# A change to a kernel

A Trainium2 kernel in Tile. Each change is traced through the code before it is run; then its result is given, and at the end why.

## The inputs

The reference program's inputs, by name, type and shape:

~~~text
x: float32 [3327, 64]
adj: float32 [3327, 3327]
L0_gnn_W1: float32 [64, 64]
L0_gnn_wih1: float32 [192, 64]
L0_gnn_whh1: float32 [192, 64]
L0_gnn_bih1: float32 [192]
L0_gnn_bhh1: float32 [192]
L0_gnn_W2: float32 [64, 64]
L0_gnn_wih2: float32 [192, 64]
L0_gnn_whh2: float32 [192, 64]
L0_gnn_bih2: float32 [192]
L0_gnn_bhh2: float32 [192]
L1_gnn_weight: float32 [64, 64]
L1_gnn_bias: float32 [64]
L2_gnn_W0: float32 [64, 64]
L2_gnn_b0: float32 [64]
L2_gnn_W1: float32 [64, 64]
L2_gnn_b1: float32 [64]
L2_gnn_W2: float32 [64, 64]
L2_gnn_b2: float32 [64]
L3_gnn_W: float32 [2, 128, 64]
~~~

## The kernel

This version passes the check below.

~~~python
from collections import deque
from contextlib import ExitStack
import concourse.bass as bass
import concourse.tile as tile
from concourse import mybir
from concourse.masks import make_identity
from concourse._compat import with_exitstack
F32 = mybir.dt.float32
BF16 = mybir.dt.bfloat16
I16 = mybir.dt.int16
AF = mybir.ActivationFunctionType
ALU = mybir.AluOpType
AX = mybir.AxisListType
N, D = 3327, 64
P = 128
NB = 13
NQ = 2 * NB
HALF = NB * P
NP = 2 * HALF
CH = [(0, 3), (3, 6), (6, 9), (9, 13), (3, 5), (5, 6)]
NC = 4
PARTS = (4, 5)
CWM = 512
GROUPS = [(0, 1), (2, 3)]
GWM = 7 * P
EPS = 1e-5
TWO7 = float(2 ** 7)
TWO27 = float(2 ** 27)
CAP = 100.0
BITS = (CAP - 128.0) * TWO7
W1, IH1, HH1, W2, IH2, HH2 = 0, 1, 4, 7, 8, 11
WL1, WL2, WL3 = 14, 15, 18
NW = 22
BI1, BH1, BI2, BH2, BL1 = 0, 3, 6, 9, 12
NBIAS = 13
PLAIN, RANKED, SQUARED = range(3)
KIND = [PLAIN, PLAIN, RANKED, SQUARED, SQUARED, SQUARED, PLAIN, PLAIN]
COUNT = -1
NBUF = 20
LOAD = 44
PREPARE = 6
MASK = 24
EXPAND = 3
RESERVE = 3
SPECIAL = None
STREAM_US = 0.86
def chunk_of(b):
    return next(c for c, (b0, b1) in enumerate(CH[:NC]) if b0 <= b < b1)
def sources_of(*chunks):
    return [s * NB + b for c in chunks for s in range(2) for b in range(*CH[c])]
def upper(n):
    return slice(n * D, (n + 1) * D)
@with_exitstack
def kernel_body(
    ctx: ExitStack,
    tc: tile.TileContext,
    x: bass.AP,
    adjT: bass.AP,
    weights: bass.AP,
    bias_cols: bass.AP,
    bias_rows: bass.AP,
    out: bass.AP,
):
    nc = tc.nc
    const = ctx.enter_context(tc.tile_pool(name="const", bufs=1))
    feat = ctx.enter_context(tc.tile_pool(name="feat", bufs=2))
    work = ctx.enter_context(tc.tile_pool(name="work", bufs=4))
    psum = ctx.enter_context(tc.tile_pool(name="psum", bufs=1, space=bass.MemoryType.PSUM))
    ET = mybir.EngineType
    ctx.enter_context(tc.manual_schedule(engines={ET.PE, ET.DVE, ET.Activation, ET.Pool, ET.SP}))
    xs = const.tile([P, NB, 2, D], F32, name="xs")
    for g0, g1 in (CH[0], (CH[0][1], NB)):
        nc.sync.dma_start(out=xs[:, g0:g1], in_=x[:, g0:g1])
    slots = [const.tile([P, 2, GWM], F32, name=f"adj{i}") for i in range(NBUF)]
    mhalf = const.tile([P, 8], F32, name="mhalf")
    nc.gpsimd.memset(mhalf, -0.5)
    bd = const.tile([P, 4, P], F32, name="bd")
    cells = const.tile([P, 2, 2, 4, D], F32, name="cells")
    stage = const.tile([P, 7 * D + NBIAS], F32, name="stage")
    w3 = const.tile([P, 2, 2, D], F32, name="w3")
    both = [const.tile([P, 2, (b1 - b0) * P], F32, name=f"both{c}") for c, (b0, b1) in enumerate(CH[:NC])]
    both += [both[1][:, :, (CH[c][0] - CH[1][0]) * P:(CH[c][1] - CH[1][0]) * P] for c in PARTS]
    bcol = const.tile([P, NBIAS], F32, name="bcol")
    brow = const.tile([P, 4, D], F32, name="brow")
    hopcol = const.tile([P, 2], F32, name="hopcol")
    ident = const.tile([P, P], F32, name="ident")
    make_identity(nc, ident)
    tri = const.tile([P, P], BF16, name="tri")
    behind = const.tile([P, NQ - 1 + D], BF16, name="behind")
    bitsb = const.tile([P, 1], F32, name="bitsb")
    totals = [const.tile([P, sum(CH[c][1] - CH[c][0] for c in g) * P], BF16, name=f"totals{i}")
              for i, g in enumerate(GROUPS)]
    lastw = [const.tile([P, sum(CH[c][1] - CH[c][0] for c in g) * P], I16, name=f"lastw{i}")
             for i, g in enumerate(GROUPS)]
    lasty = const.tile([P, 2, 3, D], BF16, name="lasty")
    bsum = const.tile([P, 2, 2], F32, name="bsum")
    nc.gpsimd.memset(behind, 0.0)
    nc.gpsimd.memset(behind[:, 0:NQ], 1.0)
    nc.gpsimd.affine_select(out=behind[:, NQ - 1:NQ], in_=behind[:, NQ - 1:NQ], pattern=[[0, 1]],
                            compare_op=ALU.is_gt, fill=0.0, base=2 - P, channel_multiplier=1)
    def load_cell(cell):
        nc.sync.dma_start(out=stage[upper(0), :7 * D].rearrange("p (w f) -> p w f", f=D),
                          in_=weights[:, (W1, W2)[cell]:(W1, W2)[cell] + 7])
        if cell == 0:
            nc.sync.dma_start(out=stage[upper(0), 7 * D:], in_=bias_cols)
    def unfold_cell(cell):
        n = 3 * D + (NBIAS if cell == 0 else 0)
        i, ps = take()
        for h in range(2):
            nc.tensor.matmul(ps[upper(h), :n], ident[:, :D], stage[:, 4 * D:4 * D + n], start=True, stop=True)
        v = ps[:, :3 * D].rearrange("p (g f) -> p g f", f=D)
        for h in range(2):
            nc.vector.tensor_copy(cells[upper(1 - h), cell, h, 0:3], v[upper(1 - h)])
        if cell == 0:
            nc.vector.tensor_copy(bcol, ps[:, 3 * D:n])
        give(i)
    def fold_cell(cell):
        i, ps = take()
        for n in range(2):
            for h in range(2):
                nc.tensor.matmul(ps[upper(h), upper(n)], stage[:, :D], ident[:, :D], start=True, stop=True)
        tr = work.tile([P, P], F32, name="t2")
        nc.scalar.copy(tr, ps[:, :P])
        give(i)
        yield 1.0
        i, ps = take()
        mm(ps[:, :3 * D], tr, stage[:, D:4 * D])
        v = ps[:, :3 * D].rearrange("p (g f) -> p g f", f=D)
        for h in range(2):
            nc.vector.tensor_copy(cells[upper(h), cell, h, 0:2], v[upper(h), 0:2])
            nc.vector.tensor_copy(cells[upper(h), cell, h, 3], v[upper(h), 2])
        give(i)
    ahead = {}
    rooms = [None, None]
    def ahead_of_cell(c):
        finish(c)
        g = c // 2
        if rooms[g] is None:
            rooms[g] = Mask(sum(width(ch) for ch in GROUPS[g]))
        w0 = (CH[c][0] - CH[GROUPS[g][0]][0]) * P
        ahead[c] = rooms[g].view.rearrange("p s w -> p (s w)").bitcast(F32)[:, w0:w0 + width(c)]
        i, ps = take()
        for s in range(2):
            nc.tensor.matmul(ps[upper(1 - s), :width(c)], cells[:, 0, s, 2, :], both[c][:, s], start=True, stop=True)
        nc.scalar.copy(ahead[c], ps[:, :width(c)])
        give(i)
    def product(i, j):
        n, ps = take()
        mm(ps[:, :P], bd[:, i, :], ident)
        tr = work.tile([P, P], F32, name="t2")
        nc.scalar.copy(tr, ps[:, :P])
        give(n)
        yield 1.0
        n, ps = take()
        mm(ps[:, :P], tr, bd[:, j, :])
        nc.scalar.copy(bd[:, i, :], ps[:, :P])
        give(n)
        yield 1.0
    def fold_hops():
        i, ps = take()
        for n in range(3):
            for h in range(2):
                nc.tensor.matmul(ps[upper(h), n * P:(n + 1) * P], brow[:, n], ident, start=True, stop=True)
        cols = work.tile([P, CWM], F32, name="t2")
        nc.scalar.copy(cols[:, :3 * P], ps[:, :3 * P])
        give(i)
        yield 1.0
        yield from product(2, 3)
        i, ps = take()
        mm(ps[:, :D], cols[:, :P], bd[:, 2, :D])
        mm(ps[:, D:2 * D], bd[:, 3, :], cols[:, P:P + D])
        nc.vector.tensor_copy(brow[:, 0], ps[:, :D])
        nc.vector.tensor_copy(hopcol[:, 0:1], ps[:, D:D + 1])
        nc.vector.tensor_copy(hopcol[:, 1:2], cols[:, 2 * P:2 * P + 1])
        give(i)
        yield 1.0
        yield from product(1, 2)
    def more_constants():
        nc.gpsimd.memset(stage, 0.0)
        nc.gpsimd.memset(cells, 0.0)
        for c in range(NC):
            for h in range(2):
                nc.gpsimd.memset(both[c][upper(h), h], 0.0)
        nc.gpsimd.memset(bd, 0.0)
        yield 5.0
        load_cell(0)
        yield 20.0
        unfold_cell(0)
        yield 1.0
        full = work.tile([P, P], BF16, name="t2")
        nc.gpsimd.memset(full, -TWO7)
        nc.gpsimd.affine_select(out=tri, in_=full, pattern=[[-1, P]], compare_op=ALU.is_gt, fill=0.0,
                                base=0, channel_multiplier=1)
        nc.gpsimd.affine_select(out=tri, in_=tri, pattern=[[-1, P]], compare_op=ALU.not_equal, fill=TWO7 * TWO7,
                                base=0, channel_multiplier=1)
        nc.gpsimd.memset(tri[:, P - 1:P], 0.0)
        nc.gpsimd.memset(bitsb, BITS)
        nc.gpsimd.memset(lasty, 0.0)
        wide = work.tile([P, P], F32, name="t2")
        nc.gpsimd.memset(wide, 0.0)
        for i, (bi, bh) in enumerate(((BI1, BH1), (BI2, BH2))):
            nc.vector.tensor_add(bsum[:, i], bcol[:, bi:bi + 2], bcol[:, bh:bh + 2])
        nc.vector.tensor_scalar(wide[0:D], wide[0:D], bcol[0:D, BL1:BL1 + 1], None, op0=ALU.add)
        yield 3.0
        i, ps = take()
        mm(ps[:, :D], wide, ident[:, :D])
        nc.vector.tensor_copy(brow[:, 3], ps[:, :D])
        give(i)
        yield 1.0
        yield from fold_cell(0)
        for c in range(NC):
            yield 1.0
            ahead_of_cell(c)
        yield 50.0
        load_cell(1)
        yield 20.0
        unfold_cell(1)
        yield from fold_cell(1)
        yield 30.0
        for h in range(2):
            nc.sync.dma_start(out=bd[upper(h), :, upper(h)], in_=weights[:, WL1:WL3])
            for i in range(2):
                nc.sync.dma_start(out=w3[upper(h), :, i], in_=weights[:, WL3 + (h + i) % 2:NW:2])
        yield 5.0
        nc.sync.dma_start(
            out=brow[:, 0:3],
            in_=bass.AP(tensor=bias_rows.tensor, offset=bias_rows.offset, ap=[[0, P], [D, 3], [1, D]]),
        )
        yield 22.0
        yield from fold_hops()
    def blocks(c):
        return CH[c][1] - CH[c][0]
    def width(c):
        return blocks(c) * P
    def mm(out, lhsT, rhs, start=True, stop=True):
        for h in range(2):
            hs = slice(h * D, (h + 1) * D)
            nc.tensor.matmul(out[hs], lhsT[:, hs], rhs, start=start, stop=stop)
    idle_sums, idle_temps = deque(range(4)), deque(range(4, 8))
    banks = [psum.tile([P, CWM], F32, name=f"sum{i}") for i in range(4)]
    banks += [psum.tile([P, CWM], F32, name=f"temp{i}") for i in range(4)]
    released = [0] * 8
    def take(sums=False, either=True):
        either = either and not sums
        pool = idle_sums if sums else idle_temps
        if either and idle_sums and (not pool or released[idle_sums[0]] < released[pool[0]]):
            pool = idle_sums
        for c in list(tasks):
            if not pool and c not in running:
                advance(c)
        i = pool.popleft()
        return i, banks[i]
    def give(i):
        released[i] = max(released) + 1
        (idle_sums if i < 4 else idle_temps).append(i)
    def nodes(c):
        return feat.tile([P, blocks(c), 2, D], F32, name=f"y{c}")
    def flat(t):
        return t.rearrange("p b s d -> p b (s d)")
    def groups(t):
        return t.rearrange("p b s d -> p (b s) d")
    def xchunk(c):
        return xs[:, CH[c][0]:CH[c][1]]
    def view(ps, c):
        return ps[:, :width(c)].rearrange("p (b f) -> p b f", f=P)
    tasks = {}
    running = set()
    def advance(c):
        running.add(c)
        try:
            tasks[c][1] = next(tasks[c][0])
        except StopIteration:
            del tasks[c]
        running.discard(c)
    def begin(c, task):
        finish(c)
        tasks[c] = [task, 0.0]
        advance(c)
    def finish(c):
        while c in tasks:
            advance(c)
    def later_task(us, task):
        yield us
        yield from task
    def spend(us):
        for c in list(tasks):
            if c in tasks and c not in running:
                tasks[c][1] -= us
                if tasks[c][1] <= 0:
                    advance(c)
    y = [[None] * NC for _ in range(8)]
    after = [None] * 8
    sums = {}
    dead = deque(range(NBUF))
    class Tile:
        def __init__(self, q, g, in_place, early=False):
            self.q, self.g, self.in_place, self.early, self.uses = q, g, in_place, early, 0
            self.b0 = CH[GROUPS[g][0]][0]
            self.w = sum(width(c) for c in GROUPS[g])
            self.slot = self.mask = None
            self.squares = set()
        def cols(self, c):
            w0 = (CH[c][0] - self.b0) * P
            return slice(w0, w0 + width(c))
        def load(self):
            self.slot = dead.popleft()
            w0 = self.b0 * P
            nc.sync.dma_start(out=slots[self.slot][:, :, :self.w],
                              in_=adjT[self.q * P:(self.q + 1) * P, :].rearrange(
                                  "p (s w) -> p s w", s=2)[:, :, w0:w0 + self.w])
        def view(self, *c):
            return slots[self.slot][:, :, self.cols(*c) if c else slice(0, self.w)]
        def used(self):
            self.uses -= 1
            if self.uses == 0:
                dead.append(self.slot)
    spare = deque()
    class Mask:
        def __init__(self, w):
            if not spare:
                i = dead.popleft()
                spare.extend([(i, 0), (i, 1)])
            self.at = spare.popleft()
            i, h = self.at
            both = slots[i].bitcast(BF16).rearrange("p s w -> p (s w)")
            self.view = both[:, h * 2 * GWM:h * 2 * GWM + 2 * w].rearrange("p (s w) -> p s w", s=2)
        def free(self):
            i, h = self.at
            if (i, 1 - h) in spare:
                spare.remove((i, 1 - h))
                dead.append(i)
            else:
                spare.append(self.at)
    def square(sq, v, turn):
        if turn % 3 or any(ch in tasks or (2, ch) in sums for ch in range(NC)):
            nc.scalar.activation(sq, v, AF.Square)
        else:
            nc.vector.tensor_tensor(sq, v, v, ALU.mult)
    def prepare(k, c, t):
        if t is SPECIAL:
            return
        kind = KIND[k] if k != COUNT else COUNT
        if kind in (RANKED, COUNT) and t.mask is None:
            make_mask(t, kind)
        if kind == SQUARED and t.in_place and c not in t.squares:
            t.squares.add(c)
            relief["squares"] = True
            square(t.view(c), t.view(c), t.q + c)
    pieces = deque()
    relief = {"squares": False, "pieces": False}
    def make_mask(t, kind):
        t.mask = Mask(t.w)
        rows = P - 1 if kind == RANKED else P
        def piece(half):
            nc.vector.tensor_scalar(t.mask.view[:rows, half], t.view()[:rows, half], 0.0, None, op0=ALU.not_equal)
            if half == 0 and kind == RANKED:
                for ch in GROUPS[t.g]:
                    finish(("count", ch))
                nc.gpsimd.dma_start(out=t.mask.view[P - 1:P], in_=totals[t.g][t.q:t.q + D + 1:D, :])
            if half == 1:
                t.used()
        pieces.extend([(t, 0, piece), (t, 1, piece)])
    def mask_pieces(n=0, t=None):
        while pieces and (n > 0 or any(u is t for u, _, _ in pieces)):
            _, half, piece = pieces.popleft()
            piece(half)
            n -= 1
    def expand(k, c, t):
        if k == COUNT:
            return None
        w = width(c)
        if t is SPECIAL:
            g = c // 2
            w0 = (CH[c][0] - CH[GROUPS[g][0]][0]) * P
            finish(NC + 1 + g)
            return lastw[g][:, w0:w0 + w].bitcast(BF16)
        if KIND[k] == PLAIN or (KIND[k] == SQUARED and t.in_place):
            return t.view(c)
        if KIND[k] == SQUARED:
            room = Mask(t.w)
            wide = room.view.rearrange("p s w -> p (s w)").bitcast(F32)[:, :2 * w].rearrange("p (s w) -> p s w", s=2)
            square(wide, t.view(c), t.q + c)
            squared[k, c, t] = room
            return wide
        wide = work.tile([P, 2, CWM], I16, name="e", bufs=4)[:, :, :w]
        mask_pieces(t=t)
        for s in range(2):
            i, ps = take()
            mm(ps[:, :w], tri, t.mask.view[:, s, t.cols(c)])
            own = chunk_of(t.q % NB) in GROUPS[t.g]
            busy = any((k - 1, ch) in sums for ch in GROUPS[t.g])
            if t.g == 1 and not own and not relief["squares"]:
                on_vector = s and c == GROUPS[1][1]
            elif relief["pieces"]:
                on_vector = s and (t.q + c) % 4
            else:
                on_vector = s and (own if t.g == 0 and (own or busy) else c == GROUPS[t.g][1] or t.g == 1 and not own)
            if on_vector:
                nc.vector.tensor_scalar(wide[:, s], ps[:, :w], BITS, 0.0, op0=ALU.add, op1=ALU.max)
            else:
                nc.scalar.activation(wide[:, s], ps[:, :w], AF.Relu, bias=bitsb)
            give(i)
        spend(STREAM_US * w / CWM * 0.5)
        if c == GROUPS[t.g][1]:
            t.mask.free()
        return wide.bitcast(BF16)
    counts = {}
    squared = {}
    def count(t, first, last):
        mask_pieces(t=t)
        for c in GROUPS[t.g]:
            w = width(c)
            if first:
                counts[c] = take(either=False)
            for s in range(2):
                nc.tensor.matmul(counts[c][1][s * D:(s + 1) * D, :w], behind[:, NQ - 1 - t.q:NQ - 1 - t.q + D],
                                 t.mask.view[:, s, t.cols(c)], start=first, stop=last)
            spend(STREAM_US * w / CWM * 0.25)
            if last:
                begin(("count", c), count_done(c))
        t.mask.free()
    def count_done(c):
        g = c // 2
        w = width(c)
        w0 = (CH[c][0] - CH[GROUPS[g][0]][0]) * P
        i, ps = counts.pop(c)
        yield 0.8
        nc.scalar.copy(totals[g][:, w0:w0 + w], ps[:, :w])
        give(i)
    def last_sources(g):
        w = sum(width(c) for c in GROUPS[g])
        w0 = CH[GROUPS[g][0]][0] * P
        room = Mask(w)
        v = room.view.rearrange("p s w -> p (s w)").bitcast(F32)
        nc.gpsimd.memset(v, 0.0)
        yield 4.0
        rows = adjT.rearrange("(q p) (s n) -> q p s n", p=P, s=2)
        for s in range(2):
            nc.sync.dma_start(out=v[s * D:s * D + NQ], in_=rows[:, P - 1, s, w0:w0 + w])
        yield 12.0
        nc.vector.tensor_scalar(v, v, 0.0, 129.0 * TWO7, op0=ALU.not_equal, op1=ALU.mult)
        for c in GROUPS[g]:
            finish(("count", c))
        yield 1.0
        nc.vector.scalar_tensor_tensor(v, totals[g], -TWO7, v, op0=ALU.mult, op1=ALU.add)
        yield 1.5
        nc.scalar.activation(lastw[g], v, AF.Relu, bias=bitsb)
        room.free()
    def propagate(k, c, t, rhs, first, last):
        if k == COUNT:
            count(t, first, last)
            return
        w = width(c)
        if first:
            sums[k, c] = [take(sums=True) for _ in range(2 if k == 7 and c == PARTS[1] else 1)]
            sums[k, c] = [sums[k, c][0], sums[k, c][-1]]
        acc = sums[k, c]
        if t is SPECIAL:
            for ch in range(NC):
                while y[k][ch] is None:
                    advance(ch)
            terms = [[lasty[:, h, i, :] for h in range(2)] for i in range(3)]
            rhs = [rhs, rhs]
        else:
            s, b = divmod(t.q, NB)
            cs = chunk_of(b)
            if y[k][cs] is None:
                finish(cs)
            terms = [[yk[:, b - CH[cs][0], s, :]] * 2 for yk in (y[k][cs] if KIND[k] == RANKED else [y[k][cs]])]
            rhs = [rhs[:, h, :] for h in range(2)]
            if KIND[k] != RANKED:
                t.used()
            if (k, c, t) in squared:
                squared.pop((k, c, t)).free()
        for n, yq in enumerate(terms):
            for h in range(2):
                nc.tensor.matmul(acc[h][1][h * D:(h + 1) * D, :w], yq[h], rhs[h], start=first and n == 0,
                                 stop=last and n == len(terms) - 1)
        if t is not SPECIAL and t.early and t.mask is None:
            make_mask(t, RANKED)
        spend(STREAM_US * w / CWM * (0.75 if KIND[k] == RANKED else 1.0))
        if last:
            begin(c, after[k](c, sums.pop((k, c))))
    units = []
    def put(k, c, t):
        units.append((k, c, t))
        if k == COUNT or KIND[k] != RANKED or c == GROUPS[t.g][0]:
            t.uses += 1
    class Counting:
        def __init__(self, g, lag):
            self.g, self.lag, self.waiting = g, lag, deque()
        def add(self, t):
            self.waiting.append(t)
            if len(self.waiting) > self.lag:
                self.next()
        def next(self):
            put(COUNT, self.g, self.waiting.popleft())
        def rest(self):
            while self.waiting:
                self.next()
    def alone(g, k, sweep, lag=None, parts=False):
        tiles = [Tile(q, g, KIND[k] == SQUARED) for q in sources_of(*range(NC))]
        counting = Counting(g, lag)
        chunks = (GROUPS[g][0], *PARTS) if parts else GROUPS[g]
        for t in tiles[:NQ - sweep]:
            for c in chunks:
                put(k, c, t)
            if lag is not None:
                counting.add(t)
        for c in chunks:
            for t in tiles[NQ - sweep:]:
                put(k, c, t)
                if lag is not None and c == GROUPS[g][0]:
                    counting.add(t)
        counting.rest()
    def joint(g, k, sweep, later, keep, lag=None):
        a, b = GROUPS[g]
        in_place = KIND[k] != PLAIN and KIND[k + 1] == SQUARED
        early = (KIND[k], KIND[k + 1]) == (PLAIN, RANKED)
        waiting = deque()
        counting = Counting(g, lag)
        def both(t):
            for c in (a, b):
                put(k, c, t)
            if lag is not None:
                counting.add(t)
        def second(n):
            for _ in range(n):
                if waiting:
                    t = waiting.popleft()
                    for c in (a, b):
                        put(k + 1, c, t)
        for q in sources_of(*GROUPS[1 - g]):
            t = Tile(q, g, in_place, early)
            both(t)
            waiting.append(t)
            if len(waiting) > later:
                second(1)
        own = [[Tile(q, g, in_place, early) for q in sources_of(c)] for c in (a, b)]
        all_own = own[0] + own[1]
        for n, t in enumerate(all_own[:-sweep]):
            both(t)
            second(len(waiting) + n + 1 > later if early else min(2, len(waiting) - keep))
        counting.rest()
        for c in (a, b):
            for t in all_own[-sweep:]:
                put(k, c, t)
                if lag is not None and c == a:
                    counting.add(t)
            if KIND[k] == RANKED:
                units.append((k, c, SPECIAL))
        counting.rest()
        second(len(waiting))
        for t in own[0]:
            for c in (a, b):
                put(k + 1, c, t)
        for c in (a, b):
            for t in own[1]:
                put(k + 1, c, t)
            if KIND[k + 1] == RANKED:
                units.append((k + 1, c, SPECIAL))
    def is_masked(k, c, t):
        return k != COUNT and KIND[k] == RANKED and t is not SPECIAL and not t.early and t.mask is None
    def run():
        total = {}
        for k, c, t in units:
            total[k, c] = total.get((k, c), 0) + 1
        done = {}
        loaded, masked, prepared, expanded = 0, 0, 0, deque()
        for i, (k, c, t) in enumerate(units):
            while loaded < len(units) and loaded < i + LOAD:
                u = units[loaded][2]
                if u is not SPECIAL and u.slot is None:
                    if len(dead) <= RESERVE and loaded > i + EXPAND:
                        break
                    u.load()
                loaded += 1
            while masked < min(loaded, i + MASK):
                if is_masked(*units[masked]):
                    if not spare and len(dead) <= RESERVE + 1:
                        break
                    make_mask(units[masked][2], RANKED)
                masked += 1
            while prepared < min(loaded, i + PREPARE):
                prepare(*units[prepared])
                prepared += 1
            while len(expanded) < min(EXPAND + 1, len(units) - i):
                assert prepared > i + len(expanded)
                expanded.append(expand(*units[i + len(expanded)]))
            relief["pieces"] = False
            if k != 2:
                mask_pieces(1 + len(pieces) // 6)
            elif not (c in GROUPS[0] and (t is SPECIAL or chunk_of(t.q % NB) in GROUPS[0])):
                mask_pieces(1)
            elif all(y[2][ch] is not None for ch in GROUPS[0]):
                relief["pieces"] = t is not SPECIAL
                if i % 2 == 0:
                    mask_pieces(1)
            n = done[k, c] = done.get((k, c), 0) + 1
            propagate(k, c, t, expanded.popleft(), n == 1, n == total[k, c])
    def evacuate(acc, c, busy=False):
        m = work.tile([P, CWM], F32, name="t2")[:, :width(c)]
        if c % 2 or busy:
            nc.scalar.copy(m, acc[0][1][:, :width(c)])
        else:
            nc.vector.tensor_copy(m, acc[0][1][:, :width(c)])
        give(acc[0][0])
        return m
    def dense_to_nodes(ft, w, c):
        i, ps = take()
        v = view(ps, c)
        for b in range(blocks(c)):
            mm(v[:, b, :], ft[:, b * P:(b + 1) * P], bd[:, w - WL1, :])
        return i, v
    def stacked_to_nodes(c, w):
        i, ps = take()
        v = view(ps, c)
        for b in range(blocks(c)):
            for s in range(2):
                for n in range(2):
                    nc.tensor.matmul(v[upper(n), b, upper(s)], both[c][:, s, b * P + n * D:b * P + (n + 1) * D], w(s),
                                     start=True, stop=True)
        return i, v
    def transpose_to_nodes(ft, c):
        i, ps = take()
        v = view(ps, c)
        for b in range(blocks(c)):
            for s in range(2):
                mm(v[:, b, upper(s)], ft[:, b * P:(b + 1) * P], ident[:, upper(1 - s)])
        return i, v
    def transpose_to_features(h, c):
        i, ps = take()
        for b in range(blocks(c)):
            for s in range(2):
                nc.tensor.matmul(ps[upper(1 - s), b * P:(b + 1) * P], h[:, b, s, :], ident, start=True, stop=True)
        for s in range(2):
            nc.scalar.copy(both[c][upper(1 - s), s], ps[upper(1 - s), :width(c)])
        give(i)
    def transpose_on_vector(h, c):
        for s in range(2):
            to = both[c][:, s].rearrange("p (b q n) -> p b q n", q=4, n=32)
            for q in range(4):
                for f in range(2):
                    at = (1 - s) * D + f * 32
                    nc.vector.transpose(to[at:at + 32, :, q], h[q * 32:(q + 1) * 32, :, s, f * 32:(f + 1) * 32])
                if q % 2:
                    yield 1.5
    def sums_to_nodes(acc, c, bias):
        m = work.tile([P, CWM], F32, name="t2")[:, :width(c)]
        nc.scalar.activation(m, acc[0][1][:, :width(c)], AF.Identity, bias=hopcol[:, bias:bias + 1])
        give(acc[0][0])
        yield 0.8
        v = m.rearrange("p (b q n) -> p b q n", q=4, n=32)
        yk = nodes(c)
        for s in range(2):
            for f in range(2):
                at = s * D + f * 32
                for q in range(4):
                    nc.vector.transpose(yk[q * 32:(q + 1) * 32, :, s, f * 32:(f + 1) * 32], v[at:at + 32, :, q])
                yield 1.2
        return yk
    def evacuate_stacked(acc, c):
        nc.scalar.copy(both[c][upper(0), 0], acc[0][1][upper(0), :width(c)])
        nc.vector.tensor_copy(both[c][upper(1), 1], acc[1][1][upper(1), :width(c)])
        for i in {acc[0][0], acc[1][0]}:
            give(i)
    def layernorm_relu(h, c, scale=None, pace=1.0, squares_on_scalar=False):
        n = 2 * blocks(c)
        v = groups(xchunk(c))
        st = work.tile([P, 4, 8], F32, name="st", bufs=4)
        xc = work.tile([P, 8, D], F32, name="t2")
        nc.vector.tensor_reduce(st[:, 0, :n], v, AX.X, ALU.add)
        nc.vector.tensor_scalar(st[:, 1, :n], st[:, 0, :n], 1.0 / D, None, op0=ALU.mult)
        nc.vector.tensor_tensor(xc[:, :n], v, st[:, 1, :n, None].to_broadcast([P, n, D]), ALU.subtract)
        yield 1.5 * pace
        if squares_on_scalar:
            nc.scalar.activation(groups(h), xc[:, :n], AF.Square)
        else:
            nc.vector.tensor_tensor(groups(h), xc[:, :n], xc[:, :n], ALU.mult)
        nc.vector.tensor_reduce(st[:, 2, :n], groups(h), AX.X, ALU.add)
        nc.vector.tensor_scalar(st[:, 2, :n], st[:, 2, :n], 1.0 / D, EPS, op0=ALU.mult, op1=ALU.add)
        yield 1.5 * pace
        nc.gpsimd.tensor_tensor(st[:, 3, :n], st[:, 2, :n], mhalf[:, :n], ALU.pow)
        yield 1.5 * pace
        if scale is not None:
            nc.vector.tensor_scalar(st[:, 3, :n], st[:, 3, :n], scale, None, op0=ALU.mult)
        nc.vector.scalar_tensor_tensor(groups(h), xc[:, :n], 0.0, st[:, 3, :n, None].to_broadcast([P, n, D]),
                                       op0=ALU.max, op1=ALU.mult)
    def residual(v, c, relu=False):
        if relu:
            nc.vector.scalar_tensor_tensor(flat(xchunk(c)), v[1], 0.0, flat(xchunk(c)), op0=ALU.max, op1=ALU.add)
        else:
            nc.vector.tensor_tensor(flat(xchunk(c)), flat(xchunk(c)), v[1], ALU.add)
        give(v[0])
    def add_row(c, i):
        n = 2 * blocks(c)
        nc.vector.tensor_tensor(groups(xchunk(c)), groups(xchunk(c)),
                                brow[:, i:i + 1, :].to_broadcast([P, n, D]), ALU.add)
    def gru(acc, c, bi, bh, cell, pace=1.0):
        w = width(c)
        evacuate_stacked(acc, c)
        yield 0.8 * pace
        at = dead.popleft()
        r, z, d = (slots[at].rearrange("p s w -> p (s w)")[:, i * CWM:i * CWM + w] for i in range(3))
        def gate(g):
            i, ps = take()
            for s in range(2):
                nc.tensor.matmul(ps[upper(1 - s), :w], cells[:, cell, s, g, :], both[c][:, s], start=True, stop=True)
            return i, ps
        for g, v in enumerate((r, z)):
            i, ps = gate(g)
            nc.scalar.activation(v, ps[:, :w], AF.Sigmoid, bias=bsum[:, cell, g:g + 1])
            give(i)
        nh = None if cell == 0 else gate(2)
        ni = gate(3)
        yield 1.0 * pace
        nc.vector.scalar_tensor_tensor(r, ahead[c] if nh is None else nh[1][:, :w], bcol[:, bh + 2:bh + 3], r,
                                       op0=ALU.add, op1=ALU.mult)
        nc.vector.tensor_tensor(r, r, ni[1][:, :w], ALU.add)
        give(ni[0])
        if nh is not None:
            give(nh[0])
        else:
            del ahead[c]
            if not any(ch in ahead for ch in GROUPS[c // 2]):
                rooms[c // 2].free()
        yield 1.0 * pace
        nc.scalar.activation(r, r, AF.Tanh, bias=bcol[:, bi + 2:bi + 3])
        yield 0.8 * pace
        for s in range(2):
            u = upper(1 - s)
            nc.vector.tensor_tensor(d[u], both[c][u, s], r[u], ALU.subtract)
        nc.vector.tensor_tensor(d, d, z, ALU.mult)
        nc.vector.tensor_tensor(d, d, r, ALU.add)
        if cell == 0:
            nc.vector.tensor_scalar(both[c][upper(0), 1], d[upper(0)], 0.0, None, op0=ALU.max)
        yield 2.4 * pace
        if cell == 0:
            nc.scalar.activation(both[c][upper(1), 0], d[upper(1)], AF.Relu)
            yield 1.0 * pace
        return at, d
    def in_three(h, c):
        room = both[c].bitcast(BF16).rearrange("p s w -> p (s w)")[:, :blocks(c) * 2 * 3 * D]
        room = room.rearrange("p (b s i d) -> p b s i d", s=2, i=3, d=D)
        terms = [room[:, :, :, i, :] for i in range(3)]
        for i in range(2):
            yield 0.8
            nc.scalar.copy(terms[i], h)
            yield 0.8
            nc.vector.tensor_tensor(terms[2] if i else h, h, terms[i], ALU.subtract)
        yield 1.5
        b0, b1 = CH[c]
        for s in range(2):
            for k in range(2):
                q = k * D + s * NB
                nc.gpsimd.dma_start(out=lasty[q + b0:q + b1, k], in_=room[P - 1:P, :, s])
        return terms
    def before_0(c):
        h = nodes(c)
        yield from layernorm_relu(h, c)
        y[0][c] = h
        yield 12.0 + 3.0 * c
        transpose_to_features(h, c)
    def after_0(c, acc):
        at, _ = yield from gru(acc, c, BI1, BH1, 0)
        dead.append(at)
        i, v = stacked_to_nodes(c, lambda s: ident[:, upper(1 - s)])
        yield 0.8
        yk = nodes(c)
        nc.vector.tensor_copy(flat(yk), v)
        give(i)
        y[1][c] = yk
    def after_1(c, acc):
        pace = 1.0 if c in GROUPS[0] else 1.2
        at, h2T = yield from gru(acc, c, BI2, BH2, 1, pace)
        v = transpose_to_nodes(h2T, c)
        dead.append(at)
        yield 0.8 * pace
        residual(v, c, relu=True)
        yk = nodes(c)
        yield from layernorm_relu(yk, c, TWO27, 1.2 * pace, squares_on_scalar=c in GROUPS[1])
        y[2][c] = yield from in_three(yk, c)
        yield 80.0 if c in GROUPS[1] else 14.0
        add_row(c, 3)
    def after_2(c, acc):
        m = evacuate(acc, c)
        yield 1.4
        v = dense_to_nodes(m, WL1, c)
        yield 1.2
        residual(v, c)
        yk = nodes(c)
        yield from layernorm_relu(yk, c, squares_on_scalar=c in GROUPS[0])
        y[3][c] = yk
    def after_3(c, acc):
        m = evacuate(acc, c)
        yield 0.8
        v = dense_to_nodes(m, WL2, c)
        yield 0.8
        yk = nodes(c)
        n = 2 * blocks(c)
        nc.vector.tensor_tensor(groups(yk), v[1].rearrange("p b (s d) -> p (b s) d", d=D),
                                brow[:, 0:1, :].to_broadcast([P, n, D]), ALU.add)
        give(v[0])
        y[4][c] = yk
    def after_4(c, acc):
        y[5][c] = yield from sums_to_nodes(acc, c, 0)
    def after_5(c, acc):
        if c in GROUPS[1]:
            yk = yield from sums_to_nodes(acc, c, 1)
            nc.vector.tensor_tensor(flat(xchunk(c)), flat(xchunk(c)), flat(yk), ALU.add)
        else:
            m = work.tile([P, CWM], F32, name="t2")[:, :width(c)]
            nc.scalar.activation(m, acc[0][1][:, :width(c)], AF.Identity, bias=hopcol[:, 1:2])
            give(acc[0][0])
            yield 1.0
            i, ps = take()
            v = view(ps, c)
            for b in range(blocks(c)):
                mm(v[:, b, :], m[:, b * P:(b + 1) * P], ident)
            yield 1.0
            residual((i, v), c)
            yk = nodes(c)
        yield from layernorm_relu(yk, c)
        y[6][c] = yk
        yield 8.0
        yield from transpose_on_vector(yk, c)
    def after_6(c, acc):
        evacuate_stacked(acc, c)
        yield 0.8
        v = stacked_to_nodes(c, lambda s: w3[:, 0, s])
        yk = nodes(c)
        nc.scalar.activation(flat(yk), v[1], AF.Tanh)
        give(v[0])
        y[7][c] = yk
        yield 8.0
        yield from transpose_on_vector(yk, c)
    def after_7(c, acc):
        evacuate_stacked(acc, c)
        yield 0.8
        v = stacked_to_nodes(c, lambda s: w3[:, 1, s])
        t = work.tile([P, 4, 2, D], F32, name="t2")[:, :blocks(c)]
        nc.scalar.activation(flat(t), v[1], AF.Tanh)
        give(v[0])
        yield 0.8
        nc.vector.tensor_tensor(flat(xchunk(c)), flat(xchunk(c)), flat(t), ALU.add)
        g0, g1 = CH[c]
        nc.scalar.dma_start(out=out[:, g0:g1], in_=xs[:, g0:g1])
    after[:] = [after_0, after_1, after_2, after_3, after_4, after_5, after_6, after_7]
    alone(0, 0, sweep=2, lag=5)
    joint(1, 0, sweep=6, later=4, keep=3, lag=2)
    joint(0, 1, sweep=4, later=20, keep=0)
    joint(1, 2, sweep=6, later=6, keep=1)
    joint(0, 3, sweep=8, later=4, keep=4)
    joint(1, 4, sweep=8, later=4, keep=4)
    joint(0, 5, sweep=8, later=6, keep=4)
    joint(1, 6, sweep=8, later=4, keep=4)
    alone(0, 7, sweep=6, parts=True)
    for c in (0, 0, 1, 0, 1, 2, 1, 2, 3, 2, 3, 3):
        if c in tasks:
            advance(c)
        else:
            begin(c, before_0(c))
    begin(NC, more_constants())
    begin(NC + 1, later_task(130.0, last_sources(0)))
    begin(NC + 2, later_task(155.0, last_sources(1)))
    run()
    for c in list(tasks):
        finish(c)
def kernel(**inputs):
    import numpy as np
    import concourse.bacc as bacc
    from concourse.bass_utils import run_bass_kernel_spmd
    a = {k: np.asarray(v) for k, v in inputs.items()}
    xp = np.zeros((NP, D), a["x"].dtype)
    xp[:N] = a["x"]
    adjT = np.zeros((NP, NP), a["adj"].dtype)
    adjT[:N, :N] = a["adj"].T
    def gates(w):
        return [w[g * D:(g + 1) * D].T for g in range(3)]
    mats = [a["L0_gnn_W1"], *gates(a["L0_gnn_wih1"]), *gates(a["L0_gnn_whh1"]),
            a["L0_gnn_W2"], *gates(a["L0_gnn_wih2"]), *gates(a["L0_gnn_whh2"]),
            a["L1_gnn_weight"], a["L2_gnn_W0"].T, a["L2_gnn_W1"].T, a["L2_gnn_W2"].T,
            a["L3_gnn_W"][0, :D], a["L3_gnn_W"][0, D:], a["L3_gnn_W"][1, :D], a["L3_gnn_W"][1, D:]]
    cols = [a["L0_gnn_bih1"].reshape(3, D), a["L0_gnn_bhh1"].reshape(3, D),
            a["L0_gnn_bih2"].reshape(3, D), a["L0_gnn_bhh2"].reshape(3, D), a["L1_gnn_bias"][None]]
    arrays = {
        "in_x": np.ascontiguousarray(xp.reshape(2, NB, P, D).transpose(2, 1, 0, 3)),
        "in_adjT": adjT,
        "in_weights": np.ascontiguousarray(np.stack(mats, axis=1)),
        "in_bias_cols": np.ascontiguousarray(np.concatenate(cols, axis=0).T),
        "in_bias_rows": np.stack([a["L2_gnn_b0"], a["L2_gnn_b1"], a["L2_gnn_b2"]]),
    }
    nc = bacc.Bacc("TRN2", target_bir_lowering=False, num_devices=1)
    args = [nc.dram_tensor(k, v.shape, mybir.dt.from_np(v.dtype), kind="ExternalInput").ap()
            for k, v in arrays.items()]
    args.append(nc.dram_tensor("out_0", (P, NB, 2, D), F32, kind="ExternalOutput").ap())
    with tile.TileContext(nc) as tc:
        kernel_body(tc, *args)
    r = run_bass_kernel_spmd(nc, [arrays], core_ids=[0])
    got = r.results[0]["out_0"]
    return np.ascontiguousarray(got.transpose(2, 1, 0, 3).reshape(NP, D)[:N])
~~~

## The check

Each version is built for the chip and then run in the instruction-level simulator with its race detector on. The run must end, and the outputs must be finite and agree with the reference within bounds. A version can fail by a data race, a semaphore race, a deadlock, NaN or inf, wrong values, a read of memory that it has not written, or a refusal by the build. The simulator fills memory that was never written with NaN and refuses most reads of bytes that still belong to an earlier tile. Tile gives a tile its slot at its first write; tiles of one tag take their slots in the order in which the code first writes them, while other ready work may be reordered; a deadlock over slots is found when the kernel is built.

## Change 1, to the kernel above

~~~diff
--- before.py
+++ after.py
@@ -226,7 +226,7 @@
             out=brow[:, 0:3],
             in_=bass.AP(tensor=bias_rows.tensor, offset=bias_rows.offset, ap=[[0, P], [D, 3], [1, D]]),
         )
-        yield 22.0
+        yield 13.0
         yield from fold_hops()
     def blocks(c):
         return CH[c][1] - CH[c][0]
@@ -512,8 +512,8 @@
                 put(k, c, t)
                 if lag is not None and c == GROUPS[g][0]:
                     counting.add(t)
-        counting.rest()
-    def joint(g, k, sweep, later, keep, lag=None):
+        return counting
+    def joint(g, k, sweep, later, keep, lag=None, counting_before=None):
         a, b = GROUPS[g]
         in_place = KIND[k] != PLAIN and KIND[k + 1] == SQUARED
         early = (KIND[k], KIND[k + 1]) == (PLAIN, RANKED)
@@ -533,6 +533,8 @@
         for q in sources_of(*GROUPS[1 - g]):
             t = Tile(q, g, in_place, early)
             both(t)
+            if counting_before is not None and counting_before.waiting:
+                counting_before.next()
             waiting.append(t)
             if len(waiting) > later:
                 second(1)
@@ -793,7 +795,7 @@
         y[3][c] = yk
     def after_3(c, acc):
         m = evacuate(acc, c)
-        yield 0.8
+        yield 1.3
         v = dense_to_nodes(m, WL2, c)
         yield 0.8
         yk = nodes(c)
@@ -826,7 +828,7 @@
         yield from transpose_on_vector(yk, c)
     def after_6(c, acc):
         evacuate_stacked(acc, c)
-        yield 0.8
+        yield 1.3
         v = stacked_to_nodes(c, lambda s: w3[:, 0, s])
         yk = nodes(c)
         nc.scalar.activation(flat(yk), v[1], AF.Tanh)
@@ -836,7 +838,7 @@
         yield from transpose_on_vector(yk, c)
     def after_7(c, acc):
         evacuate_stacked(acc, c)
-        yield 0.8
+        yield 1.3
         v = stacked_to_nodes(c, lambda s: w3[:, 1, s])
         t = work.tile([P, 4, 2, D], F32, name="t2")[:, :blocks(c)]
         nc.scalar.activation(flat(t), v[1], AF.Tanh)
@@ -846,8 +848,8 @@
         g0, g1 = CH[c]
         nc.scalar.dma_start(out=out[:, g0:g1], in_=xs[:, g0:g1])
     after[:] = [after_0, after_1, after_2, after_3, after_4, after_5, after_6, after_7]
-    alone(0, 0, sweep=2, lag=5)
-    joint(1, 0, sweep=6, later=4, keep=3, lag=2)
+    rest = alone(0, 0, sweep=2, lag=5)
+    joint(1, 0, sweep=6, later=4, keep=3, lag=2, counting_before=rest)
     joint(0, 1, sweep=4, later=20, keep=0)
     joint(1, 2, sweep=6, later=6, keep=1)
     joint(0, 3, sweep=8, later=4, keep=4)
@@ -862,7 +864,7 @@
             begin(c, before_0(c))
     begin(NC, more_constants())
     begin(NC + 1, later_task(130.0, last_sources(0)))
-    begin(NC + 2, later_task(155.0, last_sources(1)))
+    begin(NC + 2, later_task(136.0, last_sources(1)))
     run()
     for c in list(tasks):
         finish(c)
~~~

### Trace

1. The hunks, in order.
 - `more_constants`: the wait before `fold_hops` goes from 22.0 to 13.0. It touches `brow`, `bd`, `hopcol` and tag `t2`.
 - `alone` no longer calls `counting.rest()` at its end and returns `counting`; `joint` gains `counting_before`.
 - `joint`, first loop: one `counting_before.next()` per tile. It touches the unit order, the `counts` banks, masks and slots.
 - `after_3`, `after_6`, `after_7`: 0.8 becomes 1.3. This touches a `t2` tile in `after_3` and `both[c]` in the others.
 - The calls: `rest` is passed from `alone(0, 0, ...)` to `joint(1, 0, ...)`.
 - `last_sources(1)` starts after 136.0 instead of 155.0. It touches a `Mask`, `totals[1]` and `lastw[1]`.

2. `fold_hops` earlier. The yields before it add to about 163 in the old code and 154 in the new, plus overshoot. It writes `bd[:, 2]`, read only in `fold_hops`, and `bd[:, 1]`, `brow[:, 0]` and `hopcol`, first used in `after_3` to `after_5`, so earlier emission only helps. It holds at most two `t2` tiles (`cols`, `tr`) and moves towards the gap before `after_1(0)`. Nothing is found.

3. The 0.8 to 1.3 waits. `after_3` keeps `m` 0.5 longer, one `t2` of four. In `after_6`, a consumer of `y[7]` that comes early calls `finish(cs)`. `after_7` on parts 4 and 5 uses views of `both[1]`, filled by `after_6(1)`, which ran a whole `joint(1, 6)` earlier. These close.

4. The new unit order. `alone(0, 0, lag=5)` adds 26 tiles, so 5 remain in `waiting`. `joint(1, 0)` first runs 12 tiles from chunks 0 and 1. With `lag=2` and `later=4`, and C0 and C1 for the counts of group 0 and 1:
 - i=0 and i=1: (0,2), (0,3), C0.
 - i=2 and i=3: (0,2), (0,3), C1, C0.
 - i=4: (0,2), (0,3), C1, last C0, then (1,2,t0), (1,3,t0).
 All five are drained, and `total[-1, 0]` is still 26, so `first` and `last` are right for each group.

5. Question: are there banks enough while both counts are open? `counts[c] = take(either=False)` draws only from `idle_temps`, banks 4 to 7. Chunks 0 and 1 hold two, and from i=2 chunks 2 and 3 hold the other two. So from i=2 until `count_done(0)` no temp bank is idle, and every other `take()` must use a sum bank. Of the four sum banks, `sums[0,2]` and `sums[0,3]` hold two; those of chunks 0 and 1 came back in `evacuate_stacked`, which runs inside `begin`. Two are idle, and `sums[1,2]` and `sums[1,3]` need exactly those two at the end of i=4. The question is whether a task holds one then.

6. The clock must be run by hand. A spend is 0.645 for width 384 and 0.86 for 512; C0 spends 2 × 0.16125, C1 spends 0.16125 + 0.215.
 `after_0(0)` begins first. Its steps come out as gates during (0,1), `ni` given at i=0, `tanh` at i=0, the `d` step at i=1, relu at i=2. At i=3 (0,2) it reaches `stacked_to_nodes` and takes a sum bank; at i=3 (0,3) it gives that bank back and sets `y[1][0]`.

7. `after_0(1)` begins after the last (0,1) unit, with 0.8 left.
 - i=0: 0.8 − 0.645 = 0.155; the 0.86 advances it to the gates; 1.0 − 0.3225 = 0.6775.
 - i=1: 0.0325; the 0.86 gives `ni`; 1.0 − 0.3225 = 0.6775.
 - i=2: 0.0325; the 0.86 runs `tanh`; 0.8 − 0.37625 − 0.3225 = 0.10125. The C1 takes find two idle temps, since no task holds a bank here.
 - i=3: the 0.645 runs the `d` step; 2.4 − 0.86 − 0.37625 − 0.3225 = 0.84125.
 - i=4: 0.19625; the 0.86 runs the relu; 1.0 − 0.37625 − 0.3225 = 0.30125.
 During the last C0, `begin(("count", 0), ...)` and `begin(("count", 1), ...)` run, each still holding its temp across `yield 0.8`; ("count", 0) stands at 0.63875 afterwards.

8. Unit (1,2,t0). `take(sums=True)` takes one of the two idle sum banks. Its `spend(0.645)` walks `tasks` in insertion order, so key 1 comes before ("count", 0). Key 1 passes zero and enters `stacked_to_nodes`: `i, ps = take()`. Temps are empty and one sum bank is idle, so `if either and idle_sums and (not pool or ...)` gives it the last sum bank, kept across `yield 0.8`. ("count", 0) then returns a temp, too late to matter.

9. Unit (1,3,t0). `sums[k, c] = [take(sums=True) ...]` uses `pool = idle_sums`, now empty. The loop `for c in list(tasks): if not pool and c not in running: advance(c)` runs. The order is that of insertion: keys 0 and 1 were deleted and reinserted by `begin(c, after[k](...))`, so `NC`, `NC + 1` and `NC + 2` stand before 1. None of these three gives a sum bank on its step:
 - `NC` leaves its `yield 50.0` and loads cell 1.
 - `NC + 1` leaves its 130 wait and starts `last_sources(0)`.
 - `NC + 2` leaves its 136 wait and starts `last_sources(1)`.
 Only then is key 1 advanced and the bank given. So the take succeeds, but both timers have been cut at about virtual time 50.

10. Does the early `last_sources(1)` matter? It runs `memset`, `yield 4.0`, the DMAs, `yield 12.0`, then `finish(("count", c))` for chunks 2 and 3, `yield 1.0`, and `nc.vector.scalar_tensor_tensor(v, totals[g], ...)`. That read comes about 17 to 18 later, near 69.
 `totals[1]` is written only by `nc.scalar.copy(totals[g][:, w0:w0 + w], ...)` in `count_done(2)` and `count_done(3)`, begun at the last C1. Up to there the spends are 33.5 + 8.4 for group 0, 39.1 + 9.8 for group 1, and about nine k=1 tiles at 1.505: about 104. At 69 neither task exists, so `while c in tasks` in `finish` does nothing. The read is emitted before any write of `totals[1]`.
 For `last_sources(0)` the same shift is harmless, since both its count tasks end near 52.

11. The 136.0 by itself. Left uncut, 136 + 16 lies after 105, so that hunk alone would be safe. Its `Mask` can use the other half of the slot of `last_sources(0)`. The cut in step 9 happens with 136 or 155 alike.

12. Weighing. The fault comes from overlapping the two counts: four temp banks held, the last sum bank taken by `after_0(1)`, and a forced advance that ends the timer of `last_sources(1)`. It is fixed when the kernel is built, so every schedule has it. `totals[1]` is a `const` tile with no earlier writer, so the vector instruction reads bytes never written; wrong or NaN values could only follow from that. The forecast is a read of unwritten memory.

Verdict before the run: it reads memory that it has not written, or goes out of bounds (chance of passing: 5 in 100).

### Result

The version read memory that it had not written, or went out of bounds.

~~~text
RuntimeError: Attempt to read data for sbuf tensor totals1_114 (id: 44) accessed memory that's uninitialized
~~~

## Trying a fix

Steps 9 and 10 found this: `totals1_114` is `totals[1]`, named by `name=f"totals{i}"`; 114 and id 44 are likely serial numbers. The repair tried here is to stop `take` from cutting the delays of `NC + 1` and `NC + 2`, which never give a bank.

~~~diff
--- before.py
+++ after.py
@@ -247,5 +247,5 @@
             pool = idle_sums
         for c in list(tasks):
-            if not pool and c not in running:
+            if not pool and c not in running and c not in (NC + 1, NC + 2):
                 advance(c)
         i = pool.popleft()
~~~

The forced walk still reaches the task that holds the bank, so bank order is kept, while `last_sources(1)` waits its 136.0 and reads `totals[1]` near 153, well after the last count at about 104. The new risk is room: its `Mask` now meets the early masks of `joint(0, 1)` and the slots of `gru`. It can share a slot with `last_sources(0)`, and `RESERVE` leaves three, so a pass is likely. Chance of passing: 77 in 100.

The patched version passed the check.

The run confirms that keeping the two timers out of `take` ends the early read, with every line of change 1 kept; the patched version was not run on a chip. "which never give a bank" is too wide: `last_sources` calls `finish(("count", c))`, and `count_done` gives one. The patch gives up every forced step that `take` made on these two tasks, not only their start. `finish` still passes over a task not yet begun, so the order still rests on the delay of 136.0; a loop in `last_sources` that yields until both counts of its group have begun would tie the read to them.

## Why change 1 failed

The deciding rule is in the code: when its pool is empty, `take` resumes any task that is not already running, whatever its delay, and `finish` orders only begun tasks. Before the change, `counting.rest()` in `alone` closed the counts of group 0 before `joint` opened those of group 1, so two temp banks stayed free. On a chip (not run), `lastw[1]` would be built from whatever bytes were left in `totals[1]`, and no later line rebuilds it.

The trace in hindsight. Steps 5 to 10 decided it, and they hold. Recounting gives the same figures: five counts left over, 0.30125 remaining for key 1 before `(1,2,t0)`, a cut at about 51 and a last count near 104.4.

The patched version keeps 136.0, 13.0, 1.3 and the overlapped counts, and it passes. So the edits of steps 2, 3 and 11 are not the cause, and the overlap did harm only through the forced advance of the two timers; the walk in `take` still cuts the `yield 50.0` of `NC`, and that version passes. The order of tasks in step 9 follows from `begin` and the insertion order of the dictionary; the message does not show it.

To carry over. When work that holds buffers is moved to overlap other work, count the idle buffers at each take, and see which delayed tasks an empty pool would resume early; a `finish` on a task not yet begun orders nothing.
